# A change to a kernel

A Trainium2 kernel in raw Bass. Each change is traced through the code before it is run; then its result is given, and at the end why.

## The inputs

The reference program's inputs, by name, type and shape:

~~~text
L0_attn_x: float32 [2, 2048, 256]
L0_attn_lambdas: float32 [6, 1, 1, 256]
L0_attn_k_A: float32 [256, 64]
L0_attn_k_B: float32 [64, 256]
L0_attn_g_A: float32 [256, 128]
L0_attn_g_B: float32 [128, 256]
L0_attn_w_A: float32 [256, 64]
L0_attn_w_B: float32 [64, 256]
L0_attn_w_miu: float32 [1, 1, 256]
L0_attn_a_A: float32 [256, 64]
L0_attn_a_B: float32 [64, 256]
L0_attn_a_time: float32 [1, 1, 256]
L0_attn_x_A: float32 [256, 192]
L0_attn_x_B: float32 [6, 32, 256]
L0_attn_x_miu: float32 [1, 1, 256]
L0_attn_x_time: float32 [4, 64]
L0_attn_gn_gamma: float32 [256]
L0_attn_gn_beta: float32 [256]
L0_attn_rW: float32 [256, 256]
L0_attn_kW: float32 [256, 256]
L0_attn_vW: float32 [256, 256]
L0_attn_oW: float32 [256, 256]
L0_ffn_wi: float32 [1024, 256]
L0_ffn_bi: float32 [1024]
L0_ffn_wo: float32 [256, 1024]
L0_ffn_bo: float32 [256]
L0_ffn_lora_A: float32 [8, 16, 256]
L0_ffn_lora_B: float32 [8, 1024, 16]
L0_ffn_gate_w: float32 [8, 256]
L0_ffn_gate_b: float32 [8]
~~~

## The kernel

This version passes the check below. Parts that the changes do not touch are left out, as marked.

~~~python
import concourse.bass as bass
from concourse import mybir
from contextlib import ExitStack
import math
F32 = mybir.dt.float32
I32 = mybir.dt.int32
ALU = mybir.AluOpType
ACT = mybir.ActivationFunctionType
AX = mybir.AxisListType
B, T, C = 2, 2048, 256
H, N = 4, 64
L = 128
TILES = T // L
E, RANK, FF = 8, 16, 1024
LEVELS = int(math.log2(L))
HALF = L // 2
EPS_LN, EPS_GN = 1e-5, 1e-5 * H
R_, W_, K_, V_, A_, G_ = range(6)
MIX_ORDER = [W_, K_, A_, G_, R_, V_]
SLOT = {q: k for k, q in enumerate(MIX_ORDER)}
PAIRS = FF // 256
P_LAM, P_WMIU, P_ATIME, P_XMIU, P_XTIME, P_BI, P_COLS = 0, 12, 14, 16, 18, 20, 28
def program(nc, x, par, weights, consts, out):
    ctx = ExitStack()
    with ctx:
        def sb(name, shape, dt=F32):
            return ctx.enter_context(nc.sbuf_tensor(name, shape, dt))
        sems = {}
        def S(name):
            if name not in sems:
                sems[name] = ctx.enter_context(nc.semaphore(name))
            return sems[name]
        go = ctx.enter_context(nc.semaphore("tile_go"))
        x_first = ctx.enter_context(nc.semaphore("first_x_loaded"))
        loaded_by = [ctx.enter_context(nc.semaphore(f"weights_loaded_{i}")) for i in range(3)]
        zeroed = ctx.enter_context(nc.semaphore("buffers_zeroed"))
        zeroed_late = ctx.enter_context(nc.semaphore("big_buffers_zeroed"))
        w = {k: sb("w_" + k, list(v.shape)) for k, v in weights.items()}
        cst = {k: sb("c_" + k, list(v.shape), v.dtype) for k, v in consts.items()}
        prm = sb("prm", [128, P_COLS])
        ident, ones, headsel = cst["ident"], cst["ones"], cst["headsel"]
        mask_g, mask_x, mask_d, rev8 = cst["mask_g"], cst["mask_x"], cst["mask_d"], cst["rev8"]
        x_in = sb("x_in", [128, B, C])
# ... lines 44 to 87 left out
        nrm = sb("nrm", [128, B, L])
        nrm1 = sb("nrm1", [128, B, L])
        kinv = sb("kinv", [128, B, L])
        rr = sb("rr", [128, B, 2, L])
        kh = sb("kh", [128, B, 2, L])
        vt = sb("vt", [128, B, C])
        v_r = sb("v_r", [128, B, C])
        gate = sb("gate", [128, B, C])
        gate_r = sb("gate_r", [128, B, C])
        dg = sb("dg", [128, 3, B, 2, L])
        bonus = sb("bonus", [128, B, H])
        ar = sb("ar", [128, B, 2, 2, L])
        bk = sb("bk", [128, B, 2, 2, L])
        bkp = sb("bkp", [128, B, 2, 2, HALF])
        tot = [sb(f"tot{l}", [128, B, 2, L >> l]) for l in range(LEVELS + 1)]
        gm = sb("gm", [128, B, 2, 2, 2, 2, L])
        tinv = sb("tinv", [128, B, H, L])
        tinvT = sb("tinvT", [128, B, H, L])
        xb = sb("xb", [128, B, H, HALF])
        pp = sb("pp", [128, B, H, N])
        sa = sb("sa", [128, B, H, N])
        bkt = sb("bkt", [128, B, 2, 2, L])
        state = sb("state", [128, B, 2, 2 * N])
        yy = sb("yy", [128, B, H, N])
        s8 = sb("s8", [128, B * H])
        mean8 = sb("mean8", [128, B * H])
        yc = sb("yc", [128, B * H, N])
        ysq = sb("ysq", [128, B * H, N])
        v8 = sb("v8", [128, B * H])
        sd8 = sb("sd8", [128, B * H])
        rs8 = sb("rs8", [128, B * H])
        yn = sb("yn", [128, B, C])
        yn2 = sb("yn2", [128, B, C])
        bv = sb("bv", [128, B, H, N])
        zz = sb("zz", [128, B, C])
        zt = sb("zt", [128, 2, B, L])
        out_t = sb("out_t", [128, B, C])
        scratch = sb("scratch", [128, 4])
        scratchp = sb("scratchp", [128, 4])
        bank = [ctx.enter_context(nc.psum_tensor(f"bank{i}", [128, 512], F32)) for i in range(8)]
        GB, CB, ZB = [bank[0], bank[1]], [bank[2], bank[3]], [bank[5], bank[6]]
        DB, FB = bank[4], bank[7]
        FIRST = ["ident", "route", "gate_b", "x_A", "rev8"]
        SECOND = ["x_B", "w_A", "k_A", "a_A", "w_B", "a_B", "kW", "k_B", "rW", "vW", "g_A", "g_B", "ones", "headsel"]
        names = list(weights) + list(consts)
        GROUPS = [FIRST, SECOND, [k for k in names if k not in FIRST + SECOND]]
        def wait_loaded(engine, i):
            engine.wait_ge(loaded_by[i], 16 * (len(GROUPS[i]) + (i == 0)))
        ZEROED_LATE = (gm, state, zz, x_b, fgate)
        NZ = 4
        TOP = LEVELS - 1
        PACKED = 5
        block = ctx.enter_context(nc.Block())
        def slot(h):
            return 2 * (h % 2) + h // 2
        def left(v, m):
            return v.rearrange("p (n two m) -> p n two m", two=2, m=m)[:, :, 0, :]
        def gct(psum):
            return psum.rearrange("p (c g t) -> p g c t", c=2, g=B)
        BEFORE = [["zt"], [], [], [], [], [], ["a_B", "kW", "r"]]
        BETWEEN = [[], ["xt"], [], [], [], [], []]
        AFTER = [["o"], ["route"], ["mix"], ["miu01"], ["w_A", "miu23", "k_A"], ["a_A", "miu45", "w_B"], ["xmt", "k_B", "v", "g_A"]]
        POST = ("zt", "o")
        FFN_INV = [("base", 0), ("base", 1)]
        FFN_TR = [("lora", 0)]
        FFN_SA = [("lora", 1)]
        FFN_Y = [("diff", 0), ("diff", 1), ("diag", 0), ("base", 2), ("lora", 2), ("diag", 1), ("down", 0), ("base", 3),
                 ("lora", 3), ("diff", 2), ("diff", 3), ("down", 1)]
        LATE = [("down", 2), ("down", 3)]
        @block.tensor
        def _(pe):
            mm = nc.tensor.matmul
            tr = nc.tensor.transpose
            def ffn(kind, p, rec):
                z = ZB[p % 2]
                if kind == "base":
                    if p == 0:
                        pe.wait_ge(S("v_done"), 1)
                    if p == 1:
                        pe.wait_ge(S("hg_done"), 1)
                    if p >= 2:
                        pe.wait_ge(S("relu2_done"), 2 * (p - 2) + 2)
                    for j in range(2):
                        for c in range(2):
                            f = (2 * p + j) * 128
                            mm(z[:, j * 256:(j + 1) * 256], w["wi"][:, c, f:f + 128], xnc[:, c, :, 1:L + 1],
                               start=(j == 0 and c == 0), stop=False, skip_group_check=True)
                if kind in ("lora", "diff"):
                    e = 0 if kind == "lora" else 1
                    if kind == "lora":
                        pe.wait_ge(S("xmt_done"), 1)
                    else:
                        pe.wait_ge(S("relu1_done"), 2 * p + 2)
                    for j in range(2):
                        f = (2 * p + j) * 128
                        last = mm(z[:, j * 256:(j + 1) * 256], w["lora_B"][:, f:f + 128], xmt[:, e, :],
                                  start=False, stop=True, skip_group_check=True)
                    last.then_inc(S("z1_mm" if kind == "lora" else "z2_mm"), 1)
                if kind == "down":
                    if p < 2:
                        pe.wait_ge(S("hid_done"), p + 1)
                    if p == 0:
                        pe.wait_ge(S("gate_done"), 1)
                    for j in range(2):
                        for g in range(B):
                            f = 2 * p + j
                            last = mm(FB[:, g * C:(g + 1) * C], hid[:, p, j * 256 + g * L:j * 256 + (g + 1) * L],
                                      w["wo"][:, f, :], start=(f == 0 and g == 0), stop=(f == 2 * PAIRS - 1),
                                      skip_group_check=True)
                    last.then_inc(S("down_mm" if p < 2 else "down_late_mm"), 1)
                if kind == "diag":
                    if p == 0:
                        pe.wait_ge(S("dg_done"), 2)
                        pe.wait_ge(S("dg2_done"), 2)
                        pe.wait_ge(S("nrm_done"), 1)
                    if p == 0 and rec:
                        pe.wait_ge(S("bkt_done"), 2)
                    for j in range(3):
                        for c in range(2):
                            o = (p * 3 + j) * H + c
                            last = mm(DB[:, o:o + 3:2], dg[:, j, p, c, :], headsel[:], start=True, stop=True)
                    last.then_inc(S("diag_mm"), 1)
            def low(dst, name, q, m):
                pe.wait_ge(S("xd_done"), SLOT[q] + 1)
                for c in range(2):
                    last = mm(dst[0:m, 0:B * L], w[name][:, c, :], xd[:, q, c, :], start=(c == 0), stop=(c == 1))
                last.then_inc(S(name + "_mm"), 1)
            def to_channels(dst, src, name):
                for c in range(2):
                    for g in range(B):
                        last = tr(dst[:, (c * B + g) * L:(c * B + g + 1) * L], src[:, g, c * 128:(c + 1) * 128], ident[:])
                last.then_inc(S(name), 1)
            def piece(name, rec, post):
                if name == "xt":
                    pe.wait_ge(S("xn_done"), B)
                    to_channels(bank[4], xn, "xt_mm")
                if name == "route":
                    pe.wait_ge(S("xnc_done"), 1)
                    if post:
                        pe.wait_ge(S("o_read"), 1)
                    for g in range(B):
                        for c in range(2):
                            last = mm(bank[5][:, g * 136:(g + 1) * 136], xnc[:, c, g, 1:L + 1], w["route"][:, c, :],
                                      start=(c == 0), stop=(c == 1))
                    last.then_inc(S("route_mm"), 1)
                if name == "mix":
                    pe.wait_ge(S("xm_done"), 2)
                    if rec:
                        pe.wait_ge(S("y1_read"), 1)
                    for u, m in ((0, 128), (1, 64)):
                        for c in range(2):
                            last = mm(bank[7][0:m, u * 256:(u + 1) * 256], w["x_A"][:, c, u * 128:u * 128 + m], xm[:, c, :],
                                      start=(c == 0), stop=(c == 1))
                    last.then_inc(S("mix_mm"), 1)
                if name.startswith("miu"):
                    ks = [int(k) for k in name[3:]]
                    if ks[0] == 0:
                        pe.wait_ge(S("mixt_done"), 2)
                        if post:
                            pe.wait_ge(S("zt_done"), 1)
                    else:
                        pe.wait_ge(S("miu_read"), 2 * ks[0])
                    for c in range(2):
# ... lines 251 to 256 left out
                if name == "xmt":
                    pe.wait_ge(S("agate_done"), 2)
                    pe.wait_ge(S("xmask_done"), 2)
                    for j in range(2):
                        for g in range(B):
                            last = tr(bank[7][:, (j * B + g) * L:(j * B + g + 1) * L], xmask[:, j, g, :], ident[:])
                    last.then_inc(S("xmt_mm"), 1)
                if name == "w_A":
# ... lines 265 to 278 left out
                if name == "kW":
                    pe.wait_ge(S("miu_read"), 10)
                    for c in range(2):
                        for k in range(2):
                            mm(bank[4][:, c * 256:(c + 1) * 256], w["kW"][:, k, c * 128:(c + 1) * 128], xd[:, K_, k, :],
                               start=(c == 0 and k == 0), stop=False, skip_group_check=True)
                if name == "r":
                    pe.wait_ge(S("xd_done"), SLOT[R_] + 1)
# ... lines 287 to 315 left out
                if name == "norm":
                    pe.wait_ge(S("ksum_done"), 1)
                    mm(DB[:, 0:B * L], ones[:], ksum[:], start=True, stop=True).then_inc(S("nrm_mm"), 1)
                if name == "g_B":
                    pe.wait_ge(S("hg_done"), 1)
# ... lines 321 to 333 left out
            def gram(l, g):
# ... lines 335 to 341 left out
                if n:
                    pe.wait_ge(S("g0_stored"), n)
                    pe.wait_ge(S("g1_stored"), n)
                for kind in range(2 if l < PACKED else 1):
                    for c in range(2):
                        for p in range(2):
                            o = 64 * p
                            rhs = ar[o:o + 64, g, :, c, :].rearrange("p a (n two m) -> p a n two m", two=2, m=m)[:, :, :, 1, :]
                            keys = bk[o:o + 64, g, kind, c, :] if l < PACKED else \
                                bkp[o:o + 64, g, c, :, :].rearrange("p k n -> p (k n)")
                            last = mm(GB[p][:, (2 * kind + c) * 128:(2 * kind + c + 1) * 128], keys, rhs, start=True, stop=True)
                last.then_inc(S("g_mm"), 1)
            def inv_x(l, g):
                pe.wait_ge(S("tr_done"), 2 * (l - 1) + g + 1)
                pe.wait_ge(S("g0_stored"), 2 * l + g + 1)
                pe.wait_ge(S("g1_stored"), 2 * l + g + 1)
                for h in range(H):
                    last = mm(CB[g][:, h * HALF:(h + 1) * HALF], gm[:, g, h // 2, 0, h % 2, 0, :],
                              left(tinv[:, g, h, :], 1 << l), start=True, stop=True)
                last.then_inc(S("x_mm"), 1)
            def inv_off(l, g):
                pe.wait_ge(S("x_done"), 2 * (l - 1) + g + 1)
                for h in range(H):
                    last = mm(CB[g][:, 256 + h * HALF:256 + (h + 1) * HALF], tinvT[:, g, h, :], xb[:, g, h, :],
                              start=True, stop=True)
                last.then_inc(S("off_mm"), 1)
            def inv_tr(l, g):
                if l == 0:
                    pe.wait_ge(S("inv1_done"), 2 * g + 2)
                else:
                    pe.wait_ge(S("inv_added"), 2 * (l - 1) + g + 1)
                for h in range(H):
                    last = tr(CB[g][:, h * L:(h + 1) * L], (tinvT if l == 0 else tinv)[:, g, h, :], ident[:])
                last.then_inc(S("tr_mm"), 1)
            def top_x(g):
                pe.wait_ge(S("tr_done"), 2 * (TOP - 1) + g + 1)
                pe.wait_ge(S("g0_stored"), 2 * TOP + g + 1)
                pe.wait_ge(S("g1_stored"), 2 * TOP + g + 1)
                for h in range(H):
                    last = mm(CB[g][HALF:L, h * HALF:(h + 1) * HALF], gm[:, g, h // 2, 0, h % 2, 0, HALF:L],
                              tinv[:, g, h, 0:HALF], start=True, stop=True)
                last.then_inc(S("x_mm"), 1)
            def top_off(g):
                pe.wait_ge(S("x_done"), 2 * (TOP - 1) + g + 1)
                for h in range(H):
                    last = mm(CB[g][0:HALF, 256 + h * HALF:256 + (h + 1) * HALF], xb[HALF:L, g, h, :],
                              tinvT[HALF:L, g, h, HALF:L], start=True, stop=True)
                last.then_inc(S("off_mm"), 1)
            def keys_to_tokens(g):
                pe.wait_ge(S("bk_scaled"), 2 * TOP + g + 1)
                if g:
                    pe.wait_ge(S("bkt_done"), g)
                for j in range(2):
                    for c in range(2):
                        last = tr(DB[:, (j * 2 + c) * L:(j * 2 + c + 1) * L], bk[:, g, j, c, :], ident[:])
                last.then_inc(S("bkt_mm"), 1)
            def tile(step, front, rec, post):
                def pieces(names):
                    for name in names:
                        if post if name in POST else front:
                            piece(name, rec, post)
                def feed(todo):
                    if front:
                        for kind, p in todo:
                            ffn(kind, p, rec)
                pe.wait_ge(go, step)
                mm(bank[6][:, 0:128], ident[:], ident[:], start=True, stop=True)
                if rec:
                    ffn(*LATE[0], rec)
                for l in range(LEVELS):
                    if l == 3 and not rec:
                        wait_loaded(pe, 1)
                    pieces(BEFORE[l])
                    if rec:
                        if l >= 2:
                            inv_x(l - 1, 0)
                        gram(l, 0)
                        if l == 0:
                            ffn(*LATE[1], rec)
                        if l == 1:
                            inv_tr(0, 0)
                            inv_tr(0, 1)
                        if l >= 2:
                            inv_x(l - 1, 1)
                            inv_off(l - 1, 0)
                    pieces(BETWEEN[l])
                    if rec:
                        gram(l, 1)
                        if l >= 2:
                            inv_off(l - 1, 1)
                            inv_tr(l - 1, 0)
                    pieces(AFTER[l])
                    if rec and l >= 2:
                        inv_tr(l - 1, 1)
                pieces(["norm"])
                if rec:
                    top_x(0)
                    top_x(1)
                pieces(["g_B"])
                if not rec:
                    wait_loaded(pe, 2)
                    pe.wait_ge(zeroed_late, len(ZEROED_LATE))
                if rec:
                    for g in range(B):
                        pe.wait_ge(S("ar_scaled"), 2 * TOP + g + 1)
                        pe.wait_ge(S("g0_stored"), 2 * LEVELS)
                        pe.wait_ge(S("g1_stored"), 2 * LEVELS)
                        if g == 0:
                            pe.wait_ge(S("vr_done"), 1)
                        for c in range(2):
                            mm(GB[g][:, c * 128:(c + 1) * 128], ar[:, g, 0, c, :], state[:, g, c, :], start=True, stop=False,
                               skip_group_check=True)
# ... lines 454 to 475 left out
                if rec:
                    for g in range(B):
# ... lines 478 to 493 left out
                        last.then_inc(S("inc_mm"), 1)
                feed(FFN_Y)
            wait_loaded(pe, 0)
            pe.wait_ge(zeroed, NZ)
# ... lines 498 to 503 left out
        def _(act):
            A = nc.scalar.activation
            def relu(which, p):
                act.wait_ge(S(f"z{which}_mm"), p + 1)
                if p >= 2:
                    act.wait_ge(S("hid_done"), p - 1)
                dst = relu1 if which == 1 else relu2
                for j in range(2):
                    A(dst[:, p % 2, j * 256:(j + 1) * 256], ZB[p % 2][:, j * 256:(j + 1) * 256], ACT.Relu,
                      bias=prm[:, P_BI + 2 * p + j:P_BI + 2 * p + j + 1]).then_inc(S(f"relu{which}_done"), 1)
            def inv_tr(l, g):
                act.wait_ge(S("tr_mm"), 2 * l + g + 1)
                dst = tinv if l == 0 else tinvT
                A(dst[:, g, :, :], CB[g][:, :], ACT.Copy).then_inc(S("tr_done"), 1)
            def pack_bk(l, g):
                act.wait_ge(S("bk_scaled"), 2 * (l - 1) + g + 1)
                for kind in range(2):
                    A(bkp[:, g, :, kind, :].rearrange("p c (n m) -> p c n m", m=1 << l),
                      bk[:, g, kind, :, :].rearrange("p c (n two m) -> p c n two m", two=2, m=1 << l)[:, :, :, 0, :],
                      ACT.Copy).then_inc(S("bk_packed"), 1)
            def biased_sigmoid(dst, src, col, name):
                for c in range(2):
                    A(dst[:, :, c, :], src[:, c * 256:(c + 1) * 256].rearrange("p (g t) -> p g t", g=B), ACT.Sigmoid,
                      bias=prm[:, col + c:col + c + 1]).then_inc(S(name), 1)
            def piece(name, rec):
# ... lines 529 to 577 left out
                if name == "norm":
                    act.wait_ge(S("nrm_mm"), 1)
                    A(nrm[:, :, :], DB[:, 0:256], ACT.Sqrt).then_inc(S("nrm_done"), 1)
                    act.wait_ge(S("sig_done"), 2)
                    A(rootd[:, :, :, :], sig[:, :, :, :], ACT.Sqrt, scale=math.exp(-0.5)).then_inc(S("rootd_done"), 1)
# ... lines 583 to 590 left out
            def tile(step, front, rec, post):
                def pieces(names):
                    for name in names:
                        if post if name in POST else front:
                            piece(name, rec)
                def feed(todo):
                    if front:
                        for kind, p in todo:
                            if kind == "lora":
                                relu(1, p)
                            if kind == "diff":
                                relu(2, p)
                act.wait_ge(go, step)
# ... lines 604 to 609 left out
                for l in range(LEVELS):
                    pieces(BEFORE[l])
                    if rec and l == 1:
                        inv_tr(0, 0)
                        inv_tr(0, 1)
                    pieces(BETWEEN[l])
                    if rec and PACKED - 1 <= l < TOP:
                        pack_bk(l + 1, 0)
                    if rec and l >= 2:
                        inv_tr(l - 1, 0)
                    pieces(AFTER[l])
                    if rec and l >= 2:
                        inv_tr(l - 1, 1)
                    if rec and PACKED - 1 <= l < TOP:
                        pack_bk(l + 1, 1)
                    if l == 4 and rec:
                        if post:
                            act.wait_ge(S("out_done"), 1)
                        A(gate_r[:, :, :], gate[:, :, :], ACT.Copy).then_inc(S("gate_moved"), 1)
                        A(x_b[:, :, :], x_a[:, :, :], ACT.Copy).then_inc(S("xb_moved"), 1)
                    if l == 4 and front:
                        if rec:
                            act.wait_ge(S("xb_moved"), 1)
                        A(x_a[:, :, :], x_in[:, :, :], ACT.Copy).then_inc(S("xa_moved"), 1)
                    if l == 5 and rec:
                        act.wait_ge(S("ypre_done"), B)
                        A(ysg[:, :, :], y1[:, :, :], ACT.Sigmoid).then_inc(S("ysg_done"), 1)
# ... lines 637 to 642 left out
                if rec:
                    act.wait_ge(S("bkt_mm"), 1)
                    A(bkt[:, 0, :, :, :], DB[:, :], ACT.Copy).then_inc(S("bkt_done"), 1)
                feed(FFN_TR)
                if rec:
                    act.wait_ge(S("bkt_mm"), 2)
                    A(bkt[:, 1, :, :, :], DB[:, :], ACT.Copy).then_inc(S("bkt_done"), 1)
                    for g in range(B):
                        act.wait_ge(S("sa_mm"), g + 1)
                        A(sa[:, g, :, :], GB[g][:, 256:512], ACT.Copy).then_inc(S("sa_done"), 1)
                feed(FFN_SA)
                if rec:
                    for g in range(B):
                        act.wait_ge(S("y_mm"), g + 1)
                        A(yy[:, g, :, :], CB[g][:, 0:256], ACT.Copy).then_inc(S("y_done"), 1)
                if front:
                    if rec:
# ... lines 660 to 662 left out
                    for g in range(B):
                        A(tinvT[:, g, :, :], ident[:].unsqueeze(1).to_broadcast([128, H, L]), ACT.Copy)\
                            .then_inc(S("inv0_done"), 1)
                feed(FFN_Y[:2])
                if rec:
                    act.wait_ge(S("yc_done"), 1)
                    A(ysq[:, :, :], yc[:, :, :], ACT.Square).then_inc(S("ysq_done"), 1)
                feed(FFN_Y[2:5])
                if rec:
                    act.wait_ge(S("v8_done"), 1)
                    A(sd8[:], v8[:], ACT.Sqrt, scale=1.0 / N, bias=eps[:, 1:2]).then_inc(S("sd8_done"), 1)
                feed(FFN_Y[5:])
                A(scratch[:, 1:2], eps[:, 0:1], ACT.Copy).then_inc(S("act_end"), 1)
            wait_loaded(act, 0)
# ... lines 677 to 683 left out
        def _(pool):
            tt = nc.gpsimd.tensor_tensor
            def mixed(k, rec):
                q = MIX_ORDER[k]
                pool.wait_ge(S("miu_read"), 2 * k + 2)
                if k == 0 and rec:
                    pool.wait_ge(S("down_late_mm"), 2)
                tt(xd[:, q, :, :], mtmp[:, k % 2, :, :].rearrange("p c (g t) -> p c g t", g=B),
                   xnc[:, :, :, 1:L + 1], ALU.add).then_inc(S("xd_done"), 1)
# ... lines 693 to 705 left out
            def tile(step, front, rec, post):
                def pieces(names):
                    for name in names:
                        if front and name.startswith("miu"):
                            for k in name[3:]:
                                mixed(int(k), rec)
                pool.wait_ge(go, step)
                tt(scratchp[:, 0:1], eps[:, 0:1], eps[:, 0:1], ALU.add)
                for l in range(LEVELS):
                    pieces(BEFORE[l])
                    if rec:
                        scale_bk(l, 0)
                        scale_bk(l, 1)
                    if l == 1 and post:
                        pool.wait_ge(S("o_read"), 1)
                        tt(out_t[:, :, :], out_t[:, :, :], x_b[:, :, :], ALU.add).then_inc(S("out_done"), 1)
                    if l == 4 and rec:
                        pool.wait_ge(S("vr_done"), 1)
                        tt(bv[:, :, :, :], v_r[:, :, :].rearrange("p g (h n) -> p g h n", n=N),
                           bonus[:, :, :].unsqueeze(3).to_broadcast([128, B, H, N]), ALU.mult).then_inc(S("bv_done"), 1)
                        pool.wait_ge(S("bv_done"), 1)
                        tt(bv[:, :, :, :].rearrange("p g h n -> p g (h n)"), bv[:, :, :, :].rearrange("p g h n -> p g (h n)"),
                           w["beta"][:].unsqueeze(1).to_broadcast([128, B, C]), ALU.add).then_inc(S("bv_shifted"), 1)
                    pieces(AFTER[l])
                if front:
# ... lines 731 to 738 left out
                    pool.wait_ge(S("r_done"), 1)
                    tt(dg[:, 1, :, :, :], rr[:, :, :, :], bk[:, :, 1, :, :], ALU.mult).then_inc(S("dg_done"), 1)
                    pool.wait_ge(S("bk0_ready"), 1)
                    tt(dg[:, 0, :, :, :], rr[:, :, :, :], bk[:, :, 0, :, :], ALU.mult).then_inc(S("dg_done"), 1)
                tt(scratchp[:, 1:2], eps[:, 0:1], eps[:, 0:1], ALU.add).then_inc(S("pool_end"), 1)
            for buf in ZEROED_LATE:
# ... lines 745 to 752 left out
        def _(dve):
            v = nc.vector
            count = {}
            def run(ins, name="dve_step"):
                count[name] = count.get(name, 0) + 1
                ins.then_inc(S(name), 1)
                return name, count[name]
            def need(token):
                dve.wait_ge(S(token[0]), token[1])
            def store(l, g, p):
# ... lines 763 to 777 left out
                dst = gm[:, g, p].rearrange("p k c a (n two m) -> p (k c a) n two m", two=2, m=m)[:, :, :, 1, :]
                msk = mask_g[:, l, :].rearrange("p (n m) -> p n m", m=m).unsqueeze(1)
                run(v.copy_predicated(dst, msk.to_broadcast([128, 8, n, m]), src), f"g{p}_stored")
            def start_inverse(g):
                for p in range(2):
                    dve.wait_ge(S(f"g{p}_stored"), g + 1)
                    run(v.copy_predicated(tinvT[:, g, 2 * p:2 * p + 2, :].rearrange("p h (n two) -> p h n two", two=2)[:, :, :, 1],
                                          mask_g[:, 0, :].unsqueeze(1).to_broadcast([128, 2, HALF]),
                                          gm[:, g, p, 0, :, 0, :].rearrange("p h (n two) -> p h n two", two=2)[:, :, :, 1]),
                        "inv1_done")
            def scale_ar(l, g):
                m, n = 1 << l, HALF >> l
                dve.wait_ge(S("g_mm"), 2 * l + g + 1)
                if l:
                    dve.wait_ge(S("tot_done"), 2 * (l - 1) + g + 1)
                    dve.wait_ge(S("ar_scaled"), 2 * (l - 1) + g + 1)
                tv = tot[l][:, g, :, :].rearrange("p c (n two) -> p (c n) two", two=2)
                a = ar[:, g, :, :, :].rearrange("p a c (n two m) -> p a (c n) two m", two=2, m=m)[:, :, :, 1, :]
                run(v.tensor_tensor(a, a, tv[:, :, 0].unsqueeze(1).unsqueeze(3).to_broadcast([128, 2, 2 * n, m]),
                                    ALU.mult), "ar_scaled")
            def keep_x(l, g):
                dve.wait_ge(S("x_mm"), 2 * (l - 1) + g + 1)
                run(v.tensor_tensor(xb[:, g, :, :], CB[g][:, 0:256].rearrange("p (h n) -> p h n", h=H),
                                    mask_x[:, l, :].unsqueeze(1).to_broadcast([128, H, HALF]), ALU.mult), "x_done")
            def add_off(l, g):
                m = 1 << l
                dve.wait_ge(S("off_mm"), 2 * (l - 1) + g + 1)
                tl = tinv[:, g, :, :].rearrange("p h (n two m) -> p (h n) two m", two=2, m=m)[:, :, 0, :]
                run(v.tensor_tensor(tl, tl, CB[g][:, 256:512].rearrange("p (n m) -> p n m", m=m), ALU.add), "inv_added")
            def router(stage):
                if stage == 0:
                    dve.wait_ge(S("route_read"), 1)
                    need(run(v.tensor_tensor(lg[:, :, :], rt[:, :, 128:136],
                                             w["gate_b"][:].unsqueeze(1).to_broadcast([128, B, E]), ALU.add)))
                    t = [run(v.max(top8[:, g, :], lg[:, g, :])) for g in range(B)][-1]
                    need(t)
# ... lines 814 to 821 left out
                if stage == 1:
# ... lines 823 to 827 left out
                    need(t)
                    need(run(v.tensor_tensor(hit[:, :, :], hit[:, :, :], rev8[:].unsqueeze(1).to_broadcast([128, B, E]),
                                             ALU.mult)))
                    need(run(v.tensor_reduce(hmx[:, :], hit[:, :, :], AX.X, ALU.max)))
                    for g in range(B):
                        run(v.tensor_scalar(oh2[:, g, :], hit[:, g, :], hmx[:, g:g + 1], None, ALU.is_equal), "oh2_done")
                if stage == 2:
                    need(("oh2_done", B))
                    need(run(v.tensor_tensor(oh2[:, :, :], oh2[:, :, :], oh1[:, :, :], ALU.subtract)))
                    for j, o in enumerate((oh1, oh2)):
                        run(v.tensor_tensor(xmask[:, j, :, :].rearrange("p g (e r) -> p g e r", r=RANK),
                                            rt[:, :, 0:128].rearrange("p g (e r) -> p g e r", r=RANK),
                                            o[:, :, :].unsqueeze(3).to_broadcast([128, B, E, RANK]), ALU.mult), "xmask_done")
            def hidden(p):
                dve.wait_ge(S("relu1_done"), 2 * p + 2)
                dve.wait_ge(S("relu2_done"), 2 * p + 2)
                if p == 0:
                    dve.wait_ge(S("g_A_mm"), 1)
                run(v.tensor_tensor(hid[:, p, :], relu1[:, p % 2, :], relu2[:, p % 2, :], ALU.add), "hid_done")
            def gate_sum():
                dve.wait_ge(S("e8_done"), 2 * B)
                need(run(v.tensor_reduce(esum[:, :], e8[:, :, :], AX.X, ALU.add)))
                need(run(v.reciprocal(esum[:, :], esum[:, :])))
                need(run(v.scalar_tensor_tensor(vsum[:, :], e2[:, :], 1.0, esum[:, :], ALU.add, ALU.mult)))
            def mixed(k):
                q = MIX_ORDER[k]
                dve.wait_ge(S("miu_mm"), k // 2 + 1)
                if k >= 2:
                    dve.wait_ge(S("xd_done"), k - 1)
                for c in range(2):
                    run(v.scalar_tensor_tensor(mtmp[:, k % 2, c, :], bank[4 + 2 * (k % 2)][:, c * 256:(c + 1) * 256],
                                               prm[:, P_LAM + 2 * q + c:P_LAM + 2 * q + c + 1], dx[:, c, :],
                                               ALU.add, ALU.mult), "miu_read")
            yv = yy[:, :, :, :].rearrange("p g h n -> p (g h) n")
            def tile(step, front, rec, post):
                count.clear()
                def pieces(names):
                    for name in names:
                        if name.startswith("miu") and front:
                            for k in name[3:]:
                                mixed(int(k))
                        if name == "o" and post:
                            dve.wait_ge(S("o_mm"), 1)
                            run(v.tensor_tensor(out_t[:, :, :], bank[5][:, :].rearrange("p (g n) -> p g n", g=B),
                                                     fgate[:, :, :], ALU.mult), "o_read")
# ... lines 873 to 879 left out
                for l in range(LEVELS):
                    pieces(BEFORE[l])
                    if rec:
# ... lines 883 to 889 left out
                        if l >= 2:
                            keep_x(l - 1, 1)
                            add_off(l - 1, 0)
                    if l == 0 and front:
                        dve.wait_ge(S("std_done"), 1)
                        need(run(v.reciprocal(rstd[:, :], rstd[:, :])))
                        for g in range(B):
                            run(v.tensor_scalar(xn[:, g, :], x_in[:, g, :], mv[:, g, 0:1], rstd[:, g:g + 1],
                                                ALU.subtract, ALU.mult), "xn_done")
                    if l == 2 and rec:
                        dve.wait_ge(S("down_late_mm"), 2)
                        run(v.scalar_tensor_tensor(y1[:, :, :], w["bo"][:].unsqueeze(1).to_broadcast([128, B, C]), 2.0,
                                                        FB[:, :].rearrange("p (g n) -> p g n", g=B), ALU.mult, ALU.add), "y1_read")
                    if rec:
# ... lines 904 to 908 left out
                        if l == 0:
                            start_inverse(1)
                    if l == 1 and front:
                        need(carried)
                        dve.wait_ge(S("xnc_done"), 1)
# ... lines 914 to 916 left out
                        for c in range(2):
                            run(v.scalar_tensor_tensor(xm[:, c, :].rearrange("p (g t) -> p g t", g=B),
                                                       dx[:, c, :].rearrange("p (g t) -> p g t", g=B),
                                                       prm[:, P_XMIU + c:P_XMIU + c + 1], xnc[:, c, :, 1:L + 1],
                                                       ALU.mult, ALU.add), "xm_done")
                    if l == 3 and rec:
                        need(("y1_read", 1))
                        for g in range(B):
                            run(v.tensor_scalar(y1[:, g, :], y1[:, g, :], vsum[:, g:g + 1], None, ALU.mult), "ypre_done")
                    if l in (3, 4, 5) and front:
                        router(l - 3)
                    pieces(AFTER[l])
                    if l == 5 and front:
                        gate_sum()
                    if l == 5 and rec:
                        dve.wait_ge(S("ysg_done"), 1)
                        if post:
                            dve.wait_ge(S("o_read"), 1)
                        run(v.tensor_tensor(fgate[:, :, :], y1[:, :, :], ysg[:, :, :], ALU.mult), "fgate_done")
                    if l == 6 and front:
                        dve.wait_ge(S("sig_done"), 2)
                        if rec:
# ... lines 939 to 948 left out
                if front:
# ... lines 950 to 953 left out
                    need(run(v.tensor_tensor(kh[:, :, :, :], kraw[:, :, :, :],
                                             kinv[:, :, :].unsqueeze(2).to_broadcast([128, B, 2, L]), ALU.mult), "kh_done"))
                    dve.wait_ge(S("r_done"), 1)
                    for c in range(2):
                        run(v.scalar_tensor_tensor(dg[:, 2, :, c, :], rr[:, :, c, :], prm[:, P_XTIME + c:P_XTIME + c + 1],
                                                   kh[:, :, c, :], ALU.mult, ALU.mult), "dg2_done")
                    if rec:
                        dve.wait_ge(S("bkt_mm"), B)
                    dve.wait_ge(S("agate_done"), 2)
                    run(v.scalar_tensor_tensor(bk[:, :, 0, :, :].rearrange("p g c t -> p g (c t)"),
                                               kh[:, :, :, :].rearrange("p g c t -> p g (c t)"), 2.0,
                                               agate[:, :, :, :].rearrange("p g c t -> p g (c t)"), ALU.mult, ALU.mult),
                        "bk0_ready")
                if rec:
                    dve.wait_ge(S("tot_done"), 2 * LEVELS)
                    for g in range(B):
                        dve.wait_ge(S("inc_mm"), g + 1)
                        for c in range(2):
                            for o in (0, 64):
                                st = state[o:o + 64, g, c, o:o + 64]
                                run(v.scalar_tensor_tensor(st, st, tot[LEVELS][o:o + 64, g, c, :],
                                                           GB[g][o:o + 64, c * 128 + o:c * 128 + o + 64], ALU.mult, ALU.add))
                    dve.wait_ge(S("y_done"), B)
                    need(run(v.tensor_reduce(s8[:, :], yv, AX.X, ALU.add)))
                    need(run(v.tensor_scalar(mean8[:, :], s8[:, :], 1.0 / N, None, ALU.mult)))
                    run(v.tensor_tensor(yc[:, :, :], yv, mean8[:, :].unsqueeze(2).to_broadcast([128, B * H, N]),
                                        ALU.subtract), "yc_done")
                if front:
                    need(("d_done", 1))
                    run(v.tensor_tensor(ar[:, :, 1, :, :], rr[:, :, :, :], tot[0][:, :, :, :], ALU.mult), "ar1_ready")
                    hidden(0)
                    hidden(1)
                if rec:
                    dve.wait_ge(S("ysq_done"), 1)
                    run(v.tensor_reduce(v8[:, :], ysq[:, :, :], AX.X, ALU.add), "v8_done")
                    dve.wait_ge(S("sd8_done"), 1)
                    need(run(v.reciprocal(rs8[:, :], sd8[:, :])))
                    need(run(v.tensor_tensor(yn[:, :, :].rearrange("p g (h n) -> p (g h) n", n=N), yc[:, :, :],
                                             rs8[:, :].unsqueeze(2).to_broadcast([128, B * H, N]), ALU.mult)))
                    need(run(v.tensor_tensor(yn2[:, :, :], yn[:, :, :], w["gamma"][:].unsqueeze(1).to_broadcast([128, B, C]),
                                             ALU.mult)))
                    dve.wait_ge(S("bv_shifted"), 1)
                    need(run(v.tensor_tensor(yn[:, :, :], yn2[:, :, :], bv[:, :, :, :].rearrange("p g h n -> p g (h n)"),
                                             ALU.add)))
                    dve.wait_ge(S("gate_moved"), 1)
                    run(v.tensor_tensor(zz[:, :, :], yn[:, :, :], gate_r[:, :, :], ALU.mult), "zz_done")
                if not rec:
                    wait_loaded(dve, 2)
                    dve.wait_ge(zeroed_late, len(ZEROED_LATE))
                if front:
                    dve.wait_ge(S("diag_mm"), B)
                    if rec:
                        dve.wait_ge(S("bv_done"), 1)
                    dgp = DB[:, 0:24].rearrange("p (g j h) -> p g j h", g=B, j=3)
                    run(v.tensor_copy(bonus[:, :, :].rearrange("p g (c q) -> p g c q", q=2),
                                      dgp[:, :, 2, :].rearrange("p g (q c) -> p g c q", q=2)), "diag_read")
                    for g in range(B):
                        for j in range(2):
                            run(v.copy_predicated(gm[:, g, :, j, :, 1, :],
                                                  mask_d[:].unsqueeze(1).unsqueeze(1).to_broadcast([128, 2, 2, L]),
                                                  dgp[:, g, j, :].rearrange("p (q c) -> p q c", q=2).unsqueeze(3)
                                                  .to_broadcast([128, 2, 2, L])), "diag_read")
                    hidden(2)
                    hidden(3)
                run(v.memset(scratch[:, 3:4], 0.0), "dve_end")
            v.memset(xnc[:], 0.0).then_inc(zeroed, 1)
            v.memset(eps[:, 0:1], EPS_LN).then_inc(zeroed, 1)
            v.memset(eps[:, 1:2], EPS_GN).then_inc(zeroed, 1)
            v.memset(scratch[:], 0.0).then_inc(zeroed, 1)
            dve.wait_ge(zeroed, NZ)
            wait_loaded(dve, 0)
            tile(1, True, False, False)
            with dve.Fori(0, TILES - 1) as i:
                tile(i + 2, True, True, True)
            tile(TILES + 1, False, True, True)
            tile(TILES + 2, False, False, True)
        @block.sync
        def _(sp):
            sp.dma_start(x_in[:, :, :], x[0]).then_inc(x_first, 16)
            sp.dma_start(prm[:], par).then_inc(loaded_by[0], 16)
            def load(i):
                for k in GROUPS[i]:
                    dst, src = (w[k], weights[k]) if k in w else (cst[k], consts[k])
                    sp.dma_start(dst[:], src).then_inc(loaded_by[i], 16)
            load(0)
            sp.wait_ge(x_first, 16)
            S("x_loaded"), S("out_stored")
            nums = [s.num for s in sems.values()]
            assert len(nums) == max(nums) - min(nums) + 1
            def tile(front, rec, post, x_next, out_now):
                sp.sem_inc(go, 1)
                if front and not rec:
                    load(1)
                    load(2)
                if front:
                    sp.wait_ge(S("xn_done"), B)
                    sp.wait_ge(S("xa_moved"), 1)
                    sp.dma_start(x_in[:, :, :], x_next).then_inc(S("x_loaded"), 16)
                if post:
                    sp.wait_ge(S("out_done"), 1)
                    sp.dma_start(out_now, out_t[:, :, :]).then_inc(S("out_stored"), 16)
                if front:
                    sp.wait_ge(S("down_mm"), 2)
                    sp.wait_ge(S("x_loaded"), 16)
                if rec:
                    sp.wait_ge(S("inc_mm"), B)
                if post:
                    sp.wait_ge(S("o_mm"), 1)
                    sp.wait_ge(S("out_stored"), 16)
                for e in ("act", "pool", "dve"):
                    sp.wait_ge(S(e + "_end"), 1)
                sp.sem_clear(range(min(nums), max(nums) + 1))
            tile(True, False, False, x[1], None)
            with sp.Fori(0, TILES - 1) as i:
                tile(True, True, True, x[i + 2], out[i])
            tile(False, True, True, None, out[TILES - 1])
            tile(False, False, True, None, out[TILES])
def kernel(**inputs):
# ... lines 1072 to 1075 left out
    def halves(m):
        return np.ascontiguousarray(m.reshape(-1, 128, m.shape[-1]).transpose(1, 0, 2))
    def cols(v):
        return v.reshape(-1, 128).T
# ... lines 1080 to 1110 left out
    consts = {
        "ident": np.eye(128, dtype=np.float32), "ones": np.ones((128, 128), np.float32),
        "headsel": (tok[:, None] // 64 == np.arange(2)[None, :]).astype(np.float32),
        "mask_g": mask_g, "mask_x": mask_x, "mask_d": np.eye(128, dtype=np.int32),
        "rev8": np.broadcast_to(np.arange(8, 0, -1).astype(np.float32), (128, 8)),
# ... lines 1116 to 1120 left out
    def dram(name, arr):
        arrays[name] = np.ascontiguousarray(arr)
        return nc.dram_tensor(name, arr.shape, mybir.dt.from_np(arr.dtype), kind="ExternalInput").ap()
# ... lines 1124 to 1126 left out
    o_ap = nc.dram_tensor("out", (TILES + 1, L, B, C), F32, kind="ExternalOutput").ap()
# ... lines 1128 to 1132 left out
~~~

## The check

Each version is built for the chip and then run in the instruction-level simulator with its race detector on. The run must end, and the outputs must be finite and agree with the reference within bounds. A version can fail by a data race, a semaphore race, a deadlock, NaN or inf, wrong values, a read of memory that it has not written, or a refusal by the build. The simulator fills memory that was never written with NaN and refuses most reads of bytes that still belong to an earlier tile.

## Change 1, to the kernel above

~~~diff
--- before.py
+++ after.py
@@ -127,6 +127,7 @@
         bank = [ctx.enter_context(nc.psum_tensor(f"bank{i}", [128, 512], F32)) for i in range(8)]
         GB, CB, ZB = [bank[0], bank[1]], [bank[2], bank[3]], [bank[5], bank[6]]
         DB, FB = bank[4], bank[7]
+        DIAG = [bank[4], bank[3]]
         FIRST = ["ident", "route", "gate_b", "x_A", "rev8"]
         SECOND = ["x_B", "w_A", "k_A", "a_A", "w_B", "a_B", "kW", "k_B", "rW", "vW", "g_A", "g_B", "ones", "headsel"]
         names = list(weights) + list(consts)
@@ -151,8 +152,8 @@
         FFN_INV = [("base", 0), ("base", 1)]
         FFN_TR = [("lora", 0)]
         FFN_SA = [("lora", 1)]
-        FFN_Y = [("diff", 0), ("diff", 1), ("diag", 0), ("base", 2), ("lora", 2), ("diag", 1), ("down", 0), ("base", 3),
-                 ("lora", 3), ("diff", 2), ("diff", 3), ("down", 1)]
+        FFN_Y = [("diff", 0), ("diff", 1), ("diag", 0), ("base", 2), ("lora", 2), ("down", 0), ("base", 3), ("lora", 3),
+                 ("diff", 2), ("diag", 1), ("diff", 3), ("down", 1)]
         LATE = [("down", 2), ("down", 3)]
         @block.tensor
         def _(pe):
@@ -202,10 +203,12 @@
                         pe.wait_ge(S("nrm_done"), 1)
                     if p == 0 and rec:
                         pe.wait_ge(S("bkt_done"), 2)
+                    if p == 1 and rec:
+                        pe.wait_ge(S("y_done"), B)
                     for j in range(3):
                         for c in range(2):
-                            o = (p * 3 + j) * H + c
-                            last = mm(DB[:, o:o + 3:2], dg[:, j, p, c, :], headsel[:], start=True, stop=True)
+                            o = j * H + c
+                            last = mm(DIAG[p][:, o:o + 3:2], dg[:, j, p, c, :], headsel[:], start=True, stop=True)
                     last.then_inc(S("diag_mm"), 1)
             def low(dst, name, q, m):
                 pe.wait_ge(S("xd_done"), SLOT[q] + 1)
@@ -405,9 +408,10 @@
                         for kind, p in todo:
                             ffn(kind, p, rec)
                 pe.wait_ge(go, step)
-                mm(bank[6][:, 0:128], ident[:], ident[:], start=True, stop=True)
                 if rec:
                     ffn(*LATE[0], rec)
+                else:
+                    mm(bank[6][:, 0:128], ident[:], ident[:], start=True, stop=True)
                 for l in range(LEVELS):
                     if l == 3 and not rec:
                         wait_loaded(pe, 1)
@@ -1001,20 +1005,19 @@
                     wait_loaded(dve, 2)
                     dve.wait_ge(zeroed_late, len(ZEROED_LATE))
                 if front:
-                    dve.wait_ge(S("diag_mm"), B)
                     if rec:
                         dve.wait_ge(S("bv_done"), 1)
-                    dgp = DB[:, 0:24].rearrange("p (g j h) -> p g j h", g=B, j=3)
-                    run(v.tensor_copy(bonus[:, :, :].rearrange("p g (c q) -> p g c q", q=2),
-                                      dgp[:, :, 2, :].rearrange("p g (q c) -> p g c q", q=2)), "diag_read")
-                    for g in range(B):
+                    for g in range(B):
+                        dve.wait_ge(S("diag_mm"), g + 1)
+                        dgp = DIAG[g][:, 0:12].rearrange("p (j h) -> p j h", j=3)
                         for j in range(2):
                             run(v.copy_predicated(gm[:, g, :, j, :, 1, :],
                                                   mask_d[:].unsqueeze(1).unsqueeze(1).to_broadcast([128, 2, 2, L]),
-                                                  dgp[:, g, j, :].rearrange("p (q c) -> p q c", q=2).unsqueeze(3)
+                                                  dgp[:, j, :].rearrange("p (q c) -> p q c", q=2).unsqueeze(3)
                                                   .to_broadcast([128, 2, 2, L])), "diag_read")
-                    hidden(2)
-                    hidden(3)
+                        run(v.tensor_copy(bonus[:, g, :].rearrange("p (c q) -> p c q", q=2),
+                                          dgp[:, 2, :].rearrange("p (q c) -> p c q", q=2)), "diag_read")
+                        hidden(2 + g)
                 run(v.memset(scratch[:, 3:4], 0.0), "dve_end")
             v.memset(xnc[:], 0.0).then_inc(zeroed, 1)
             v.memset(eps[:, 0:1], EPS_LN).then_inc(zeroed, 1)
~~~

### Trace

1. The diff, hunk by hunk.
 - New list `DIAG = [bank[4], bank[3]]`, so p=0 keeps DB and p=1 goes to bank 3, which is also CB[1].
 - `FFN_Y`: ("diag", 1) moves from index 5 to after ("diff", 2).
 - PE "diag": p=1 gains `y_done >= B` under rec; the output column becomes `j * H + c` in `DIAG[p]`.
 - PE tile start: the dummy matmul into bank 6 now runs only without rec.
 - DVE tail: one `diag_mm >= B` becomes `g + 1` per g; bonus is copied per g, after the masked copies; `hidden(2 + g)` enters the loop.

2. Columns and shapes. In the new code o = 4j + c, and `o:o + 3:2` names o and o+2. For j=0: c=0 writes 0 and 2, c=1 writes 1 and 3. For j=2: 8 and 10, then 9 and 11. All of 0..11 are written on 128 partitions, since `dg[:, j, p, c, :]` has 128 columns. DVE reads `DIAG[g][:, 0:12]` as (j=3, h=4). Old column (p*3+j)*4+h maps to bank p, column 4j+h. The bonus rearrangement "(q c) -> c q" into "(c q)" is the old one with g fixed, and each gm source slice holds the same four values. Values agree.

3. Bank 3, writers before diag 1. With rec, the inverse uses CB[1], then y lands there and ACT copies it: `act.wait_ge(S("y_mm"), g + 1)`, `A(yy[:, g, :, :], CB[g][:, 0:256], ACT.Copy).then_inc(S("y_done"), 1)`. Could diag 1 overwrite bank 3 or collide with this read? PE waits for `y_done >= 2`; the second increment belongs to g=1, the bank 3 read, and it is attached to the engine instruction itself. Closed for ACT. DVE's earlier bank 3 reads are `keep_x` and `add_off`. Left-out parts of the tile functions hold the top-level reads and the y code; y itself had to reuse columns 0:256, and it consumes the finished inverse through sa, so PE stands behind the last inverse update by then.

4. Bank 3, after diag 1. DVE reads it after `diag_mm >= 2`. The remaining PE entries are diff 3 (ZB[1] = bank 6) and down 1 (FB = bank 7). The next bank 3 write is `inv_tr(0, 1)` in the next tile, behind go; SP raises go only after `dve_end`, whose memset follows these reads on DVE. In tile 1 (no rec) the printed code gives bank 3 no other user. Some front pieces are left out; the printed use of banks 2 and 3 is by the inverse and y.

5. Bank 4. After `diag_mm >= 1`, does PE touch DB while DVE reads it? The following entries are base 2, lora 2 (bank 5), down 0 (bank 7), base 3, lora 3 (bank 6), diff 2 (bank 5), diag 1 (bank 3). ACT's DB copies are done, by `bkt_done >= 2` before diag 0. The Trainium skill's PSUM page makes bank and quadrant the unit of collision, and diag 1 has left this bank, so the early read is separate from it.

6. Protection formerly given by `diag_mm >= B`. The masked copies overwrite `gm[:, g, :, j, :, 1, :]`, which the y matmuls may still read. Diag 0 follows every y and inc matmul in PE order, and the Trainium skill's TensorE page says matmuls start and end in program order. So `diag_mm >= 1` implies those reads ended, for both values of g. For bonus, Pool's read is the instruction that raises `bv_done` first; that wait is kept ahead of the loop.

7. Possible cycle through the new order. DVE now does diag reads g=0, hidden(2), `diag_mm >= 2`, reads, hidden(3).
 - hidden(2) needs relu1_done 6 and relu2_done 6. The latter needs z2_mm 3 from diff 2, which precedes diag 1 on PE.
 - PE before diff 2: base 2 needs relu2_done 2; down 0 needs hid_done 1 and gate_done; base 3 needs relu2_done 4; diff 2 needs relu1_done 6.
 - relu(1,2) and relu(2,2) need hid_done 1; relu(1,3) needs hid_done 2. DVE raised both from hidden(0) and hidden(1) before the tail.
 - diag 1 needs y_done 2, raised by ACT before any FFN_Y work.
 - diff 3 needs relu1_done 8, from relu(1,3), which needs z1_mm 4 from lora 3, already issued.
 No wait points back at diag 1 except DVE's own, and nothing on PE or ACT waits for hidden(2) in that tile. No cycle.

8. ACT slices of FFN_Y. `[:2]` is diff 0, diff 1; `[2:5]` is still diag 0, base 2, lora 2; `[5:]` yields relu(1,3), relu(2,2), relu(2,3), as before. PE issues lora 3, diff 2, diff 3 in that order, so the z1_mm and z2_mm thresholds match. The wait on `v8_done` between slices depends on DVE work ahead of the tail.

9. The removed dummy. With rec, `ffn(*LATE[0], rec)` directly follows `pe.wait_ge(go, step)`. Down 2 has no wait of its own, so a real matmul now takes the dummy's place. Its hid[:, 2] was written before `dve_end`, hence before go. Does bank 6 need the dummy's flag clear? base 1 starts with `start=(j == 0 and c == 0)`, clearing the whole bank; zt is a transpose and the miu lines are partly left out, but miu45 would reuse bank 6 after miu01 and could not lean on one dummy per tile. FB accumulation is in bank 7, untouched by it. The unread bank 6 write simply disappears.

10. Semaphores and clear. `diag_mm` has only PE's two ordered increments. Previous `diag_read` total 5, now 6; no printed wait uses it. Every increment precedes `dve_end`. PE's new `y_done` wait precedes diag 1, which precedes DVE's `diag_mm >= 2` and so SP's clear. `S("y_done")` may be created earlier, but no new semaphore lands between, so the contiguity assertion stands.

11. hid reuse. hidden(2) overwrites hid[:, 2], read by LATE[0] in the same tile; DVE waited for `down_late_mm >= 2` at l=2. The relu buffers of p%2=0 are read by hidden(2) after both counts reach 6, and no later relu rewrites them in the tile.

12. Weighing. No fault follows from the printed lines. The riskiest access is diag 1 writing bank 3 under ACT's y copy, closed by `pe.wait_ge(S("y_done"), B)`; the second is the early gm overwrite, closed by PE order before diag 0. The residue is the left-out users of banks 3 and 6. The forecast is a pass.

Verdict before the run: it passes the check (chance of passing: 88 in 100).

### Result

The version passed the check.

## Why change 1 passed

A near version failed with a data race:

~~~text
PsumBankConflict: PSUM bank conflict (core 0): PE WRITE(bank4) and the earlier DVE READ(bank4) both use PSUM bank 4, partitions 0-31, and nothing orders them: the earlier instruction is DVE instruction #62 and engine PE is only synchronized with DVE instructions through #59.
Prior Instruction I-1929 : DVE CopyPredicated out=[dt.float32@gm_set+640:[[4096, 128], [1024, 2], [256, 2], [1, 128]]] in=[dt.int32@c_mask_d_set:[[128, 128], [0, 2], [0, 2], [1, 128]], dt.float32@bank4_set+4:[[512, 128], [1, 4], [0, 128]]]  update:S[diag_read]++1
[cut]
~~~

From that version to this one:

~~~diff
--- before.py
+++ after.py
@@ -128,4 +128,5 @@
         GB, CB, ZB = [bank[0], bank[1]], [bank[2], bank[3]], [bank[5], bank[6]]
         DB, FB = bank[4], bank[7]
+        DIAG = [bank[4], bank[3]]
         FIRST = ["ident", "route", "gate_b", "x_A", "rev8"]
         SECOND = ["x_B", "w_A", "k_A", "a_A", "w_B", "a_B", "kW", "k_B", "rW", "vW", "g_A", "g_B", "ones", "headsel"]
@@ -203,8 +204,10 @@
                     if p == 0 and rec:
                         pe.wait_ge(S("bkt_done"), 2)
+                    if p == 1 and rec:
+                        pe.wait_ge(S("y_done"), B)
                     for j in range(3):
                         for c in range(2):
-                            o = (p * 3 + j) * H + c
-                            last = mm(DB[:, o:o + 3:2], dg[:, j, p, c, :], headsel[:], start=True, stop=True)
+                            o = j * H + c
+                            last = mm(DIAG[p][:, o:o + 3:2], dg[:, j, p, c, :], headsel[:], start=True, stop=True)
                     last.then_inc(S("diag_mm"), 1)
             def low(dst, name, q, m):
@@ -1003,17 +1006,16 @@
                     dve.wait_ge(zeroed_late, len(ZEROED_LATE))
                 if front:
-                    dgp = DB[:, 0:24].rearrange("p (g j h) -> p g j h", g=B, j=3)
+                    if rec:
+                        dve.wait_ge(S("bv_done"), 1)
                     for g in range(B):
                         dve.wait_ge(S("diag_mm"), g + 1)
+                        dgp = DIAG[g][:, 0:12].rearrange("p (j h) -> p j h", j=3)
                         for j in range(2):
                             run(v.copy_predicated(gm[:, g, :, j, :, 1, :],
                                                   mask_d[:].unsqueeze(1).unsqueeze(1).to_broadcast([128, 2, 2, L]),
-                                                  dgp[:, g, j, :].rearrange("p (q c) -> p q c", q=2).unsqueeze(3)
+                                                  dgp[:, j, :].rearrange("p (q c) -> p q c", q=2).unsqueeze(3)
                                                   .to_broadcast([128, 2, 2, L])), "diag_read")
-                        if g == B - 1:
-                            if rec:
-                                dve.wait_ge(S("bv_done"), 1)
-                            run(v.tensor_copy(bonus[:, :, :].rearrange("p g (c q) -> p g c q", q=2),
-                                              dgp[:, :, 2, :].rearrange("p g (q c) -> p g c q", q=2)), "diag_read")
+                        run(v.tensor_copy(bonus[:, g, :].rearrange("p (c q) -> p c q", q=2),
+                                          dgp[:, 2, :].rearrange("p (q c) -> p c q", q=2)), "diag_read")
                         hidden(2 + g)
                 run(v.memset(scratch[:, 3:4], 0.0), "dve_end")
~~~

The likeliest break was the per-g wait. Once DVE reads g=0's diagonals at `diag_mm >= 1`, PE may issue ("diag", 1) while those reads run. With both results in bank 4 that is a PE write against a DVE read of one bank, and no wait of PE on `diag_read` stands between. The line that keeps it right is `DIAG = [bank[4], bank[3]]`, used by `mm(DIAG[p][:, o:o + 3:2], ...)`: the second write goes to bank 3.

The near version had the split wait `dve.wait_ge(S("diag_mm"), g + 1)` but kept `mm(DB[:, o:o + 3:2], ...)`. Its message names a PE write and the earlier DVE CopyPredicated read, both in bank 4, with `diag_read` as the read's update; the PE instruction is likely diag 1's matmul. The source offset of 4 floats is j=1 of g=0. In the old kernel `diag_mm >= B` kept DVE out until both writes were done.

Bank 3 brings its own risk: ACT reads `CB[g][:, 0:256]` for y. `pe.wait_ge(S("y_done"), B)` closes it. The rule, one bank and quadrant for one engine at a time, is in the Trainium skill's PSUM page and in the message.

On a chip. No chip run of this version is shown, and a pass in the simulator leaves that open.

The trace in hindsight. The forecast was right. Steps 3 and 5 decided it: bank 3 is free after `y_done >= 2`, and bank 4 has no later PE write in the tile's printed order. Step 10's count holds: "Previous `diag_read` total 5, now 6" — the old code ran one copy plus 2 × 2 masked copies, 5; the new runs 2 × (2 + 1) = 6. Step 4's "The next bank 3 write is `inv_tr(0, 1)` in the next tile" is unproved, since pieces are left out. Steps 3, 4 and 9 rest partly on left-out lines; the pass settles them for the checker.

To carry over. When one wait for two PSUM results is split so that the reader starts after the first, check that the producer's second write goes to another bank or quadrant whose earlier readers are waited for, or that the producer waits for the reader of the first result before it.
